# A change to a kernel

A Trainium2 kernel in Tile for eight cores. Each change is traced through the code before it is run; then its result is given, and at the end why.

## The inputs

From the reference program:

~~~python
kernel_name = 'mk_decoder_preln_d1_seqx_r4_f71488'
~~~

The reference program's inputs, by name, type and shape, before any split over the cores:

~~~text
x: bfloat16 [32, 256, 256]
ctx_1024: bfloat16 [32, 120, 256]
mask_1x1xSxS2_fk1: bfloat16 [1, 1, 256, 120]
L0_attn_Wq: bfloat16 [256, 256]
L0_attn_bq: bfloat16 [256]
L0_attn_Wk: bfloat16 [256, 256]
L0_attn_bk: bfloat16 [256]
L0_attn_Wv: bfloat16 [256, 256]
L0_attn_bv: bfloat16 [256]
L0_attn_Wo: bfloat16 [256, 256]
L0_attn_bo: bfloat16 [256]
L0_xattn_Wq: bfloat16 [256, 256]
L0_xattn_bq: bfloat16 [256]
L0_xattn_Wk: bfloat16 [256, 256]
L0_xattn_bk: bfloat16 [256]
L0_xattn_Wv: bfloat16 [256, 256]
L0_xattn_bv: bfloat16 [256]
L0_xattn_Wo: bfloat16 [256, 256]
L0_xattn_bo: bfloat16 [256]
L0_ffn_w_gate: bfloat16 [768, 256]
L0_ffn_w_up: bfloat16 [768, 256]
L0_ffn_w_down: bfloat16 [256, 768]
~~~

## The kernel

This version passes the check below. Lines that stand in the diff are not repeated here, as marked.

~~~python
# ... lines 1 to 3 stand in the diff
F32 = mybir.dt.float32
I16 = mybir.dt.int16
U16 = mybir.dt.uint16
ALU = mybir.AluOpType
ACTF = mybir.ActivationFunctionType
AX = mybir.AxisListType
CORES = ("core_a", "core_b", "hbm")
QMAX = 32767.0
def input_shard_spec():
    return {
        "x": (CORES, None, None),
        "ctx_1024": (CORES, None, None),
        "L0_ffn_w_gate": (CORES, None),
        "L0_ffn_w_up": (CORES, None),
        "L0_ffn_w_down": (CORES, None),
    }
def band_mask():
    m = np.zeros((128, 256), np.float32)
    for j in range(4):
        for o in range(64):
            own = 64 * (j % 2)
            prev = 64 * ((j + 1) % 2)
            for k in range(64):
                if k <= o:
                    m[own + k, 64 * j + o] = 1.0
# ... lines 29 to 105 stand in the diff
    gai_ap = yflat[:, 0:6144].bitcast(I16).rearrange("p (u n) -> p u n", u=6)
    g2_ap = yflat[:, 6144:12288].rearrange("p (u n) -> p u n", u=6)
    x3T = yflat[:, 12288:14336].rearrange("p (k n) -> p k n", k=2)
# ... lines 109 to 341 stand in the diff
        for q, pap in enumerate(parts):
            nc.vector.tensor_reduce(col[:, q:q + 1], pap, axis=AX.X, op=ALU.max)
# ... lines 344 to 351 stand in the diff
        pb = pg.tile([128, 16], F32, name="pgb")
        nc.tensor.matmul(pb[:], lhsT=onesrow[:], rhs=recv[i][:].rearrange("p r f -> p (r f)"), start=True, stop=True)
        g = T([128, n], F32, f"gmax{i}")
        nc.vector.tensor_reduce(g[:], pb[:].rearrange("p (r f) -> p f r", f=2)[:, 0:n, :], axis=AX.X, op=ALU.max)
        return g
    def scalar_chain(g, prior, nm):
        s = T([128, 1], F32, "s" + nm)
        inv = T([128, 1], F32, "i" + nm)
        if prior is None:
            nc.vector.tensor_scalar(s[:], g, 1.0 / QMAX, 1e-12, ALU.mult, ALU.max)
            nc.vector.reciprocal(inv[:], s[:])
            return s, inv
        fl = T([128, 1], F32, "f" + nm)
        nc.vector.reciprocal(fl[:], prior)
        nc.vector.tensor_scalar(fl[:], fl[:], 1e-12, None, ALU.mult)
        nc.vector.tensor_scalar(s[:], g, 1.0 / QMAX, fl[:], ALU.mult, ALU.max)
        nc.vector.reciprocal(inv[:], s[:])
        real = T([128, 1], F32, "r" + nm)
        nc.vector.tensor_tensor(real[:], s[:], prior, ALU.mult)
        return real, inv
    g0 = gmax(0, [pmax[:]])
    s_x, inv_x = scalar_chain(g0[:, 0:1], None, "x")
    xi = xi_ap
    xq = T([128, 2, 1024], BF, "xq")
    for th in range(2):
        sl = slice(th * 512, th * 512 + 512)
        nc.vector.tensor_scalar(xi[:, :, sl], x3T[:, :, sl], inv_x[:], None, ALU.mult)
        nc.vector.tensor_copy(xq[:, :, sl], xi[:, :, sl])
    up = T([128, 6, 1024], BF, "up")
# ... lines 381 to 388 stand in the diff
                wap = W2[:, wi * 12 + k * 6 + u, :, :].rearrange("p r i -> p (r i)")
                for th in range(2):
# ... lines 391 to 426 stand in the diff
        sl = slice(th * 256, th * 256 + 256)
        nc.vector.tensor_scalar(upi[:, :, sl], oo[:, :, sl], inv_o[:], None, ALU.mult)
        nc.vector.tensor_copy(oq[:, :, sl], upi[:, :, sl])
    for b in range(NB):
        pm = pf.tile([128, 2, 512], F32, name="ff")
        for t in range(2):
            for u in range(6):
# ... lines 434 to 440 stand in the diff
        eng = nc.sync if r % 2 else nc.scalar
        eng.dma_start(out=out[r * 4:(r + 1) * 4].rearrange("b (t p) d -> p b t d", p=128),
                      in_=yall[:, r, :].rearrange("p (b t d) -> p b t d", b=4, t=2))
    es.close()
~~~

## The check

Each version is built for the chip and then run in the instruction-level simulator with its race detector on. The run must end, and the outputs must be finite and agree with the reference within bounds. A version can fail by a data race, a semaphore race, a deadlock, NaN or inf, wrong values, a read of memory that it has not written, or a refusal by the build. The simulator fills memory that was never written with NaN and refuses most reads of bytes that still belong to an earlier tile. Tile gives a tile its slot at its first write; tiles of one tag take their slots in the order in which the code first writes them, while other ready work may be reordered; a deadlock over slots is found when the kernel is built.

## Change 1, to the kernel above

~~~diff
--- before.py
+++ after.py
@@ -1,3 +1,5 @@
+from contextlib import ExitStack
+import ml_dtypes
 import numpy as np
 from concourse import mybir, bass
 BF = mybir.dt.bfloat16
@@ -29,77 +31,92 @@
                 elif j > 0:
                     m[prev + k, 64 * j + o] = 1.0
     return m
+WARM = 2
+class Slots:
+    def __init__(self, tiles):
+        self.free = list(tiles)
+    def get(self):
+        while not self.free:
+            yield
+        return self.free.pop(0)
+    def put(self, t):
+        self.free.append(t)
+def drain(gen):
+    for _ in gen:
+        pass
 def kernel(tc, ins, outs):
     nc = tc.nc
     out = outs[0]
     NB, S, D, S2, H = 4, 256, 256, 120, 16
-    tab = np.zeros((128, 128 + 256), np.float32)
+    p = np.arange(128)
+    tab = np.zeros((128, 384), np.float32)
     tab[:, 0:128] = np.eye(128)
-    tab[:, 128:384] = band_mask()
-    table = nc.inline_tensor(tab, name="consts_tab")
-    p = np.arange(128)
-    tab2 = np.zeros((128, 128 + 2), np.float32)
+    tab[:, 128:384] = 1.0 - band_mask()
+    table = nc.inline_tensor(tab.astype(ml_dtypes.bfloat16), name="consts_tab")
+    tab2 = np.zeros((128, 130), np.float32)
     tab2[:, 0:128] = np.eye(128)
-    tab2[:, 128] = (p % 32 < 16)
-    tab2[:, 129] = (p % 32 >= 16)
+    tab2[:, 128] = p % 32 < 16
+    tab2[:, 129] = p % 32 >= 16
     table2 = nc.inline_tensor(tab2, name="consts_tab2")
-    from contextlib import ExitStack
     es = ExitStack()
     pool = es.enter_context(tc.sbuf_pool(name="persist", bufs=1))
     def T(shape, dt, name):
         return pool.tile(shape, dt, name=name)
-    xs = []
-    for b in range(NB):
-        t = T([128, 2, D], BF, f"x{b}")
-        nc.sync.dma_start(out=t[:], in_=ins["x"][b].rearrange("(t p) d -> p t d", p=128))
-        xs.append(t)
+    xall = T([128, NB, 2, D], BF, "xall")
+    nc.sync.dma_start(out=xall[:, 0], in_=ins["x"][0].rearrange("(t p) d -> p t d", p=128))
     cst = T([128, 384], BF, "cst")
-    nc.gpsimd.dma_start(cst[:], table[:])
+    nc.scalar.dma_start(cst[:], table[:])
     cst2 = T([128, 130], F32, "cst2")
-    nc.scalar.dma_start(cst2[:], table2[:])
-    ident = cst[:, 0:128]
-    band = cst[:, 128:384]
-    ident32 = cst2[:, 0:128]
-    even = cst2[:, 128:129]
-    odd = cst2[:, 129:130]
+    nc.gpsimd.dma_start(cst2[:], table2[:])
+    ident, band = cst[:, 0:128], cst[:, 128:384]
+    ident32, even, odd = cst2[:, 0:128], cst2[:, 128:129], cst2[:, 129:130]
     W = {}
-    for i, n in enumerate(["L0_attn_Wq", "L0_attn_Wk", "L0_attn_Wv", "L0_attn_Wo",
-                           "L0_xattn_Wq", "L0_xattn_Wk", "L0_xattn_Wv", "L0_xattn_Wo"]):
-        t = T([128, 2, D], BF, "w" + n)
-        eng = nc.scalar if i % 2 else nc.sync
-        eng.dma_start(out=t[:], in_=ins[n][:, :].rearrange("(k p) d -> p k d", p=128))
-        W[n] = t
-    bias_names = ["L0_attn_bq", "L0_attn_bk", "L0_attn_bv", "L0_xattn_bq", "L0_xattn_bk", "L0_xattn_bv"]
-    braw = T([128, 6, 2], BF, "braw")
-    for i, n in enumerate(bias_names):
-        nc.gpsimd.dma_start(braw[:, i, :], ins[n][:].rearrange("(k p) -> p k", p=128))
-    bias = T([128, 6, 2], F32, "bias")
-    nc.vector.tensor_copy(bias[:], braw[:])
-    bo = {}
-    for n in ["L0_attn_bo", "L0_xattn_bo"]:
-        t = T([128, D], BF, "bb" + n)
-        nc.gpsimd.dma_start(t[:], ins[n][:].partition_broadcast(128))
-        bo[n] = t
-    ctxs = []
-    for b in range(NB):
-        t = T([S2, D], BF, f"ctx{b}")
-        nc.scalar.dma_start(out=t[:], in_=ins["ctx_1024"][b])
-        ctxs.append(t)
+    def load_w(eng, n):
+        W[n] = T([128, 2, D], BF, "w" + n)
+        eng.dma_start(out=W[n][:], in_=ins[n][:, :].rearrange("(k p) d -> p k d", p=128))
+    braw = T([128, 4, 2], BF, "braw")
+    def load_b(eng, i, n):
+        eng.dma_start(braw[:, i, :], ins[n][:].rearrange("(k p) -> p k", p=128))
+    borow = T([1, 2, D], BF, "borow")
+    load_w(nc.scalar, "L0_attn_Wq")
+    load_w(nc.sync, "L0_attn_Wk")
+    load_b(nc.scalar, 0, "L0_attn_bq")
+    load_w(nc.sync, "L0_attn_Wv")
+    nc.sync.dma_start(out=xall[:, 1:4], in_=ins["x"][1:4].rearrange("b (t p) d -> p b t d", p=128))
+    load_b(nc.scalar, 1, "L0_attn_bv")
+    load_w(nc.sync, "L0_attn_Wo")
+    nc.scalar.dma_start(borow[:, 0, :], ins["L0_attn_bo"][:].unsqueeze(0))
+    ctxs = T([S2, NB, D], BF, "ctxs")
+    nc.sync.dma_start(out=ctxs[:], in_=ins["ctx_1024"][:].rearrange("b s d -> s b d"))
+    load_w(nc.scalar, "L0_xattn_Wk")
+    load_w(nc.sync, "L0_xattn_Wv")
     mk = T([128, 2, S2], BF, "mk")
     nc.sync.dma_start(mk[:], ins["mask_1x1xSxS2_fk1"][0, 0].rearrange("(t p) k -> p t k", p=128))
+    load_w(nc.sync, "L0_xattn_Wq")
+    load_b(nc.gpsimd, 2, "L0_xattn_bq")
+    load_b(nc.gpsimd, 3, "L0_xattn_bv")
+    nc.gpsimd.dma_start(borow[:, 1, :], ins["L0_xattn_bo"][:].unsqueeze(0))
+    load_w(nc.sync, "L0_xattn_Wo")
     wgu = T([96, 2, D], BF, "wgu")
-    nc.scalar.dma_start(wgu[:, 0, :], ins["L0_ffn_w_gate"][:, :])
-    nc.scalar.dma_start(wgu[:, 1, :], ins["L0_ffn_w_up"][:, :])
+    nc.sync.dma_start(wgu[:, 0, :], ins["L0_ffn_w_gate"][:, :])
+    nc.sync.dma_start(wgu[:, 1, :], ins["L0_ffn_w_up"][:, :])
     wdn = T([32, 768], BF, "wdn")
-    nc.scalar.dma_start(wdn[:], ins["L0_ffn_w_down"][:, :])
-    mh = T([128, 1], F32, "mhalf")
+    nc.sync.dma_start(wdn[:], ins["L0_ffn_w_down"][:, :])
+    mh = T([128, 2], F32, "mhalf")
     nc.gpsimd.memset(mh[:], -0.5)
     onesrow = T([1, 128], F32, "onesrow")
     nc.gpsimd.memset(onesrow[:], 1.0)
+    onesb = T([1, 128], BF, "onesb")
+    nc.gpsimd.memset(onesb[:], 1.0)
+    onescol = T([128, 1], F32, "onescol")
+    nc.gpsimd.memset(onescol[:], 1.0)
+    bias = T([128, 4, 2], F32, "bias")
     wsh = T([128, 576], BF, "wsh")
     WG = T([128, 8, 576], BF, "WG")
     recv = [T([1, 8, 2], F32, f"recv{i}") for i in range(4)]
     snd = [T([1, 2], F32, f"snd{i}") for i in range(4)]
+    for i in (0, 2, 3):
+        nc.gpsimd.memset(snd[i][:], 0.0)
     yT = T([128, 2048], BF, "ysend")
     yall = T([128, 8, 2048], BF, "yall")
     yflat = yall[:].rearrange("p r f -> p (r f)")
@@ -109,233 +126,394 @@
     xi_ap = yflat[:, 14336:16384].bitcast(I16).rearrange("p (k n) -> p k n", k=2)
     cc = es.enter_context(tc.collective(replica_groups=[list(range(8))],
                                         shared_outs=[WG[:], *[r[:] for r in recv], yall[:]], sems=6))
+    x2a = T([128, NB, 2, D], BF, "x2a")
+    rall = T([128, 2, NB, 2, 2, 8], F32, "rall")
+    pmax = T([128, NB], F32, "pmax")
     ps = ExitStack()
-    psc = ps.enter_context(tc.psum_pool(name="psc", bufs=2))
-    pmm = ps.enter_context(tc.psum_pool(name="pmm", bufs=2))
-    pav = ps.enter_context(tc.psum_pool(name="pav", bufs=2))
-    work = es.enter_context(tc.sbuf_pool(name="work", bufs=2))
-    def mmt(shape, dt):
-        return pmm.tile(shape, dt, name="mm")
+    ap = ps.enter_context(tc.sbuf_pool(name="attn", bufs=1))
+    pp = ps.enter_context(tc.psum_pool(name="pp", bufs=1))
+    SC = Slots([pp.tile([128, 2, 512], F32, name=f"sc{i}") for i in range(2)])
+    MM = Slots([pp.tile([128, 512], F32, name=f"mm{i}") for i in range(2)])
+    AV = Slots([pp.tile([128, 512], F32, name=f"av{i}") for i in range(2)])
+    PT = Slots([ap.tile([128, 2, 2, 256], BF, name=f"P{i}") for i in range(6)])
     def lpbq(src, P, n, outap, nm):
         nb = n // 32
         s3 = src.rearrange("p (b k) -> p b k", k=32)
-        amax = T([P, nb], F32, nm + "am")
+        amax = ap.tile([P, nb], F32, name=nm + "am")
         nc.vector.tensor_reduce(amax[:], s3, axis=AX.X, op=ALU.max, apply_absolute_value=True)
-        sc = T([P, nb], F32, nm + "sc")
+        sc = ap.tile([P, nb], F32, name=nm + "sc")
         nc.vector.tensor_scalar(sc[:], amax[:], 1.0 / 7.0, 1e-12, ALU.mult, ALU.max)
-        inv = T([P, nb], F32, nm + "inv")
+        inv = ap.tile([P, nb], F32, name=nm + "inv")
         nc.vector.reciprocal(inv[:], sc[:])
-        q = T([P, n], F32, nm + "q")
+        yield
+        q = ap.tile([P, n], F32, name=nm + "q")
         nc.gpsimd.tensor_tensor(q[:].rearrange("p (b k) -> p b k", k=32), s3,
                                 inv[:].unsqueeze(2).to_broadcast([P, nb, 32]), ALU.mult)
-        qi = T([P, n], I16, nm + "qi")
-        nc.gpsimd.tensor_scalar(qi[:], q[:], 7.0, -8.0, ALU.min, ALU.max)
-        nc.vector.tensor_tensor(outap.rearrange("p (b k) -> p b k", k=32), qi[:].rearrange("p (b k) -> p b k", k=32),
+        qi = ap.tile([P, n], I16, name=nm + "qi")
+        yield
+        nc.vector.tensor_scalar(qi[:], q[:], 7.0, -8.0, ALU.min, ALU.max)
+        yield
+        nc.gpsimd.tensor_tensor(outap.rearrange("p (b k) -> p b k", k=32), qi[:].rearrange("p (b k) -> p b k", k=32),
                                 sc[:].unsqueeze(2).to_broadcast([P, nb, 32]), ALU.mult)
-    wguq = T([96, 512], BF, "wguq")
-    wdnq = T([32, 768], BF, "wdnq")
-    lpbq(wgu[:].rearrange("p a d -> p (a d)"), 96, 512, wguq[:], "gu")
-    lpbq(wdn[:], 32, 768, wdnq[:], "dn")
-    pt = mmt([128, 1024], BF)
-    for a in range(4):
-        nc.tensor.transpose(pt[:, a * 96:(a + 1) * 96], wguq[:, a * 128:(a + 1) * 128], ident[0:96, 0:96])
-    nc.vector.tensor_copy(wsh[:, 0:384], pt[:, 0:384])
-    pt = mmt([128, 1024], BF)
-    wd4 = wdnq[:].rearrange("p (r u i) -> p u r i", r=8, u=6)
-    wdp = T([32, 6, 128], BF, "wdp")
-    nc.gpsimd.tensor_copy(wdp[:].rearrange("p u (r i) -> p u r i", r=8), wd4)
-    for u in range(6):
-        nc.tensor.transpose(pt[:, u * 32:(u + 1) * 32], wdp[:, u, :], ident[0:32, 0:32])
-    nc.vector.tensor_copy(wsh[:, 384:576], pt[:, 0:192])
-    winc = cc.remote_dma_broadcast_einops(WG[:], wsh[:], remote_sem=cc.sems[0], repeat="R p f -> S p R f")
-    negI = T([S2, S2], BF, "negI")
-    nc.scalar.mul(negI[:], ident[0:S2, 0:S2], -4.0e9)
-    maskT = T([S2, S], BF, "maskT")
-    pt = mmt([128, 1024], BF)
-    for t in range(2):
-        nc.tensor.transpose(pt[0:S2, t * 128:(t + 1) * 128], mk[:, t, :], ident)
-    nc.vector.tensor_copy(maskT[:], pt[0:S2, 0:256])
-    ctxT = T([128, 2, NB * S2], BF, "ctxT")
-    for b in range(NB):
-        pt = mmt([128, 1024], BF)
-        for k in range(2):
-            nc.tensor.transpose(pt[:, k * 120:(k + 1) * 120], ctxs[b][:, k * 128:(k + 1) * 128], ident[0:S2, 0:S2])
-        nc.vector.tensor_copy(ctxT[:, :, b * S2:(b + 1) * S2], pt[:, 0:240].rearrange("p (k s) -> p k s", k=2))
-    def evac_k(dst_e, dst_o, src, bk):
-        nc.vector.tensor_scalar(dst_e, src, bk, even, ALU.add, ALU.mult)
-        nc.vector.tensor_scalar(dst_o, src, bk, odd, ALU.add, ALU.mult)
-    KX = T([128, 2, 2, NB * S2], BF, "KX")
-    for c in range(2):
-        pm = mmt([128, 512], F32)
-        for k in range(2):
-            nc.tensor.matmul(pm[:, 0:480], lhsT=W["L0_xattn_Wk"][:, k, c * 128:(c + 1) * 128], rhs=ctxT[:, k, :],
-                             start=(k == 0), stop=(k == 1))
-        evac_k(KX[:, c, 0, :], KX[:, c, 1, :], pm[:, 0:480], bias[:, 4, c:c + 1])
-    VX = []
-    for b in range(NB):
-        v = T([S2, H, 17], BF, f"VX{b}")
-        pm = mmt([128, 512], F32)
-        for k in range(2):
-            nc.tensor.matmul(pm[0:S2, 0:256], lhsT=ctxT[:, k, b * S2:(b + 1) * S2], rhs=W["L0_xattn_Wv"][:, k, :],
-                             start=(k == 0), stop=(k == 1))
-        nc.gpsimd.memset(v[:, :, 16:17], 1.0)
-        nc.scalar.copy(v[:, :, 0:16], pm[0:S2, 0:256].rearrange("p (h d) -> p h d", h=H))
-        VX.append(v)
-    def ln_stats(src_tiles, nm):
-        mv = work.tile([128, 2, 2], F32, name="mv" + nm)
-        st = work.tile([128, 2, 6], F32, name="st" + nm)
+        yield
+    for i in range(20):
+        nc.tensor.matmul(AV.free[i % 2][:, 0:384], lhsT=ident, rhs=cst[:], start=True, stop=True)
+    state = {}
+    negI = ap.tile([128, 128], BF, name="negI")
+    nc.vector.tensor_scalar(negI[:], ident, -4.0e9, None, ALU.mult)
+    def ffn_weights():
+        wguq = ap.tile([96, 512], BF, name="wguq")
+        wdnq = ap.tile([32, 768], BF, name="wdnq")
+        yield from lpbq(wgu[:].rearrange("p a d -> p (a d)"), 96, 512, wguq[:], "gu")
+        yield from lpbq(wdn[:], 32, 768, wdnq[:], "dn")
+        m = yield from MM.get()
+        pt = m[:].bitcast(BF)
+        for a in range(4):
+            nc.tensor.transpose(pt[:, a * 96:(a + 1) * 96], wguq[:, a * 128:(a + 1) * 128], ident[0:96, 0:96])
+        nc.vector.tensor_copy(wsh[:, 0:384], pt[:, 0:384])
+        MM.put(m)
+        yield
+        wdp = ap.tile([32, 6, 128], BF, name="wdp")
+        nc.gpsimd.tensor_copy(wdp[:].rearrange("p u (r i) -> p u r i", r=8),
+                              wdnq[:].rearrange("p (r u i) -> p u r i", r=8, u=6))
+        m = yield from MM.get()
+        pt = m[:].bitcast(BF)
+        for u in range(6):
+            nc.tensor.transpose(pt[:, u * 32:(u + 1) * 32], wdp[:, u, :], ident[0:32, 0:32])
+        nc.vector.tensor_copy(wsh[:, 384:576], pt[:, 0:192])
+        MM.put(m)
+        state["winc"] = cc.remote_dma_broadcast_einops(WG[:], wsh[:], remote_sem=cc.sems[0], repeat="R p f -> S p R f")
+    maskT = ap.tile([S2, S], BF, name="maskT")
+    KX = ap.tile([128, 2, 2, NB * S2], BF, name="KX")
+    VX = ap.tile([S2, NB, H, 17], BF, name="VX")
+    bos = ap.tile([1, 2, D], BF, name="bos")
+    bosb = ap.tile([128, 2, D], BF, name="bosb")
+    def bias_rows():
+        nc.vector.tensor_copy(bias[:], braw[:])
+        for i, wo in enumerate(("L0_attn_Wo", "L0_xattn_Wo")):
+            m = yield from MM.get()
+            for k in range(2):
+                nc.tensor.matmul(m[0:1, 0:256], lhsT=braw[:, 2 * i + 1, k:k + 1], rhs=W[wo][:, k, :],
+                                 start=(k == 0), stop=False)
+            nc.tensor.matmul(m[0:1, 0:256], lhsT=onesb[:, 0:1], rhs=borow[:, i, :], start=False, stop=True)
+            nc.vector.tensor_copy(bos[:, i, :], m[0:1, 0:256])
+            nc.tensor.matmul(m[:, 256:512], lhsT=onesb[:], rhs=bos[:, i, :], start=True, stop=True)
+            nc.vector.tensor_copy(bosb[:, i, :], m[:, 256:512])
+            MM.put(m)
+            yield
+        state["bos"] = True
+    def cross_kv():
+        nc.gpsimd.memset(VX[:, :, :, 16:17], 1.0)
+        ctxT = ap.tile([128, 2, NB * S2], BF, name="ctxT")
+        for b in range(NB):
+            m = yield from MM.get()
+            pt = m[:].bitcast(BF)
+            for k in range(2):
+                nc.tensor.transpose(pt[:, k * 120:(k + 1) * 120], ctxs[:, b, k * 128:(k + 1) * 128], ident[0:S2, 0:S2])
+            nc.vector.tensor_copy(ctxT[:, :, b * S2:(b + 1) * S2], pt[:, 0:240].rearrange("p (k s) -> p k s", k=2))
+            MM.put(m)
+            yield
+        m = yield from MM.get()
+        pt = m[:].bitcast(BF)
         for t in range(2):
-            nc.vector.bn_stats(st[:, t, :], src_tiles[:, t, :])
-            nc.vector.bn_aggr(mv[:, t, :], st[:, t, :])
-        ve = work.tile([128, 2], F32, name="ve" + nm)
-        nc.vector.tensor_scalar(ve[:], mv[:, :, 1], 1e-5, None, ALU.add)
-        rs = work.tile([128, 2], F32, name="rs" + nm)
-        nc.gpsimd.tensor_tensor(rs[:], ve[:], mh[:].to_broadcast([128, 2]), ALU.pow)
-        return mv, rs
-    def ln_T(src, dst):
-        mv, rs = ln_stats(src, "a")
-        xn = work.tile([128, 2, D], BF, name="xn")
+            nc.tensor.transpose(pt[0:S2, t * 128:(t + 1) * 128], mk[:, t, :], ident)
+        nc.vector.tensor_copy(maskT[:], pt[0:S2, 0:256])
+        MM.put(m)
+        yield
+        for c in range(2):
+            m = yield from MM.get()
+            for k in range(2):
+                nc.tensor.matmul(m[:, 0:480], lhsT=W["L0_xattn_Wk"][:, k, c * 128:(c + 1) * 128], rhs=ctxT[:, k, :],
+                                 start=(k == 0), stop=(k == 1))
+            evac_k(KX[:, c, 0, :], KX[:, c, 1, :], m[:, 0:480])
+            MM.put(m)
+            yield
+        for bp in range(2):
+            m = yield from MM.get()
+            for bi in range(2):
+                b = 2 * bp + bi
+                for k in range(2):
+                    nc.tensor.matmul(m[0:S2, bi * 256:(bi + 1) * 256], lhsT=ctxT[:, k, b * S2:(b + 1) * S2],
+                                     rhs=W["L0_xattn_Wv"][:, k, :], start=(k == 0), stop=(k == 1))
+            nc.scalar.copy(VX[:, 2 * bp:2 * bp + 2, :, 0:16], m[0:S2, :].rearrange("p (b h d) -> p b h d", b=2, h=H))
+            MM.put(m)
+            yield
+        state["kv"] = True
+    def evac_k(dst_e, dst_o, src):
+        nc.vector.tensor_scalar(dst_e, src, even, None, ALU.mult)
+        nc.vector.tensor_scalar(dst_o, src, odd, None, ALU.mult)
+    def ln(bt, src, dst):
+        nc_v = nc.vector
         for t in range(2):
-            nc.vector.tensor_scalar(xn[:, t, :], src[:, t, :], mv[:, t, 0:1], rs[:, t:t + 1], ALU.subtract, ALU.mult)
-        pt = mmt([128, 2, 512], BF)
+            nc_v.bn_stats(bt["st"][:, t, :], src[:, t, :])
+            nc_v.bn_aggr(bt["mv"][:, t, :], bt["st"][:, t, :])
+        nc_v.tensor_scalar(bt["ve"][:], bt["mv"][:, :, 1], 1e-5, None, ALU.add)
+        nc.gpsimd.tensor_tensor(bt["rs"][:], bt["ve"][:], mh[:], ALU.pow)
+        yield
+        for t in range(2):
+            nc_v.tensor_scalar(dst[:, t, :], src[:, t, :], bt["mv"][:, t, 0:1], bt["rs"][:, t:t + 1],
+                               ALU.subtract, ALU.mult)
+        yield
+    def transposed(src, dst, eng):
+        m = yield from MM.get()
+        pt = m[:].bitcast(BF).rearrange("p (k n) -> p k n", k=2)
         for t in range(2):
             for k in range(2):
-                nc.tensor.transpose(pt[:, k, t * 128:(t + 1) * 128], xn[:, t, k * 128:(k + 1) * 128], ident)
-        nc.vector.tensor_copy(dst, pt[:, :, 0:256])
-    def proj_T(w, rhs, c, N):
-        pm = mmt([128, 512], F32)
+                nc.tensor.transpose(pt[:, k, t * 128:(t + 1) * 128], src[:, t, k * 128:(k + 1) * 128], ident)
+        eng(dst, pt[:, :, 0:256])
+        MM.put(m)
+        yield
+    def proj(w, rhs, c):
+        m = yield from MM.get()
         for k in range(2):
-            nc.tensor.matmul(pm[:, 0:N], lhsT=w[:, k, c * 128:(c + 1) * 128], rhs=rhs[:, k, :],
+            nc.tensor.matmul(m[:, 0:256], lhsT=w[:, k, c * 128:(c + 1) * 128], rhs=rhs[:, k, :],
                              start=(k == 0), stop=(k == 1))
-        return pm[:, 0:N]
-    rall = T([128, 2, NB, 2, H], F32, "rall")
-    def finish_attn(b, which, O, bv, Wo, resid, dst):
-        aoT = work.tile([128, 2, 256], BF, name="aoT")
-        pt = mmt([128, 2, 512], BF)
+        return m
+    def q_proj(bt, which):
+        for c in range(2):
+            m = yield from proj(W[("L0_attn_Wq", "L0_xattn_Wq")[which]], bt["xnT"], c)
+            nc.scalar.activation(bt["Q"][:, c, :], m[:, 0:256], ACTF.Identity, bias=bias[:, 2 * which, c:c + 1])
+            MM.put(m)
+            yield
+    def normalise(b, which, c, o, ao):
+        r = rall[:, which, b, c]
+        o4 = o[:, 0:272].rearrange("p (t h d) -> p t h d", t=2, h=8)
+        nc.vector.reciprocal(r, o4[:, :, :, 16])
+        nc.vector.tensor_tensor(ao[:, :, c * 128:(c + 1) * 128].rearrange("p t (h d) -> p t h d", h=8),
+                                o4[:, :, :, 0:16], r.unsqueeze(3).to_broadcast([128, 2, 8, 16]), ALU.mult)
+    def add_bias_row(bt, which, src):
+        nc.gpsimd.tensor_tensor(bt["xr"][:], src[:], bosb[:, which, :].unsqueeze(1).to_broadcast([128, 2, D]), ALU.add)
+    def out_proj(bt, which, dst):
+        yield from transposed(bt["ao"], bt["aoT"][:], nc.scalar.copy)
+        m = yield from MM.get()
+        wo = W[("L0_attn_Wo", "L0_xattn_Wo")[which]]
         for t in range(2):
-            r = rall[:, which, b, t, :]
-            o3 = O[t][:].rearrange("p (h d) -> p h d", d=17)
-            nc.vector.reciprocal(r, o3[:, :, 16])
-            ao = work.tile([128, D], BF, name="ao")
-            nc.vector.tensor_tensor(ao[:].rearrange("p (h d) -> p h d", h=H), o3[:, :, 0:16],
-                                    r.unsqueeze(2).to_broadcast([128, H, 16]), ALU.mult)
+            pm = m[:, t * 256:(t + 1) * 256]
+            nc.tensor.matmul(pm, lhsT=ident, rhs=bt["xr"][:, t, :], start=True, stop=False)
             for k in range(2):
-                nc.tensor.transpose(pt[:, k, t * 128:(t + 1) * 128], ao[:, k * 128:(k + 1) * 128], ident)
-        for k in range(2):
-            nc.vector.tensor_scalar(aoT[:, k, :], pt[:, k, 0:256], bv[:, k:k + 1], None, ALU.add)
-        pm = mmt([128, 2, 256], F32)
+                nc.tensor.matmul(pm, lhsT=bt["aoT"][:, k, t * 128:(t + 1) * 128], rhs=wo[:, k, :],
+                                 start=False, stop=(k == 1))
+        nc.scalar.copy(dst, m[:].rearrange("p (t d) -> p t d", t=2))
+        MM.put(m)
+        yield
+    def self_scores(bt, c, gp):
+        sc = yield from SC.get()
+        for gi in [0, 1] * WARM:
+            nc.tensor.matmul(sc[:, gi, :], lhsT=negI[:], rhs=band.unsqueeze(1).to_broadcast([128, 2, 256]),
+                             start=True, stop=False, skip_group_check=True)
+        for e in range(2):
+            for j in range(4):
+                for gi in range(2):
+                    rows = slice(32 * (2 * gp + gi), 32 * (2 * gp + gi) + 32)
+                    q0 = 64 * j if j != 1 else 0
+                    q1 = min(64 * j + 128, 256)
+                    half = 64 * (j % 2)
+                    nc.tensor.matmul(sc[half:half + 64, gi, e * 256 + q0:e * 256 + q1],
+                                     lhsT=bt["K"][rows, c, e, 64 * j:64 * j + 64], rhs=bt["Q"][rows, c, q0:q1],
+                                     start=False, stop=(e == 1 and j == 3), skip_group_check=True)
+        P = yield from PT.get()
+        nc.scalar.activation(P[:], sc[:].rearrange("p g (e q) -> p g e q", e=2), ACTF.Exp, scale=0.25)
+        SC.put(sc)
+        return P
+    def self_av(bt, c, gp, P, o):
+        o4 = o[:, 0:272].rearrange("p (t h d) -> p t h d", t=2, h=8)
+        for gi in range(2):
+            for e in range(2):
+                hh = 2 * (2 * gp + gi) + e
+                nc.tensor.matmul(o4[:, 0, hh, :], lhsT=P[:, gi, e, 0:128], rhs=bt["V"][:, 0, 8 * c + hh, :],
+                                 start=True, stop=True)
+        for gi in range(2):
+            for e in range(2):
+                hh = 2 * (2 * gp + gi) + e
+                for half, vi in ((0, 2), (64, 1)):
+                    nc.tensor.matmul(o4[half:half + 64, 1, hh, :], lhsT=P[:, gi, e, 128 + half:192 + half],
+                                     rhs=bt["V"][:, vi, 8 * c + hh, :], start=True, stop=True)
+        PT.put(P)
+    def cross_scores(b, bt, c, gp):
+        sc = yield from SC.get()
+        for gi in [0, 1] * WARM:
+            nc.tensor.matmul(sc[0:S2, gi, :], lhsT=negI[0:S2, 0:S2], rhs=maskT[:].unsqueeze(1).to_broadcast([S2, 2, 256]),
+                             start=True, stop=False, skip_group_check=True)
+        for e in range(2):
+            for gi in range(2):
+                rows = slice(32 * (2 * gp + gi), 32 * (2 * gp + gi) + 32)
+                nc.tensor.matmul(sc[0:S2, gi, e * 256:(e + 1) * 256],
+                                 lhsT=KX[rows, c, e, b * S2:(b + 1) * S2], rhs=bt["Q"][rows, c, :],
+                                 start=False, stop=(e == 1), skip_group_check=True)
+        P = yield from PT.get()
+        nc.scalar.activation(P[0:S2], sc[0:S2].rearrange("p g (e q) -> p g e q", e=2), ACTF.Exp, scale=0.25)
+        SC.put(sc)
+        return P
+    def cross_av(b, c, gp, P, o):
+        o4 = o[:, 0:272].rearrange("p (t h d) -> p t h d", t=2, h=8)
+        for gi in range(2):
+            for e in range(2):
+                hh = 2 * (2 * gp + gi) + e
+                for t in range(2):
+                    nc.tensor.matmul(o4[:, t, hh, :], lhsT=P[0:S2, gi, e, t * 128:(t + 1) * 128],
+                                     rhs=VX[:, b, 8 * c + hh, :], start=True, stop=True)
+        PT.put(P)
+    UNITS = [(0, 0), (0, 1), (1, 0), (1, 1)]
+    def fast_attention(b, bt, which):
+        Ps = {}
+        o = None
+        for i in range(5):
+            if i < 4:
+                c, gp = UNITS[i]
+                Ps[i] = yield from (self_scores(bt, c, gp) if which == 0 else cross_scores(b, bt, c, gp))
+            yield
+            if i >= 1:
+                c, gp = UNITS[i - 1]
+                if gp == 0:
+                    o = yield from AV.get()
+                if which == 0:
+                    self_av(bt, c, gp, Ps[i - 1], o)
+                else:
+                    cross_av(b, c, gp, Ps[i - 1], o)
+                if gp == 1:
+                    normalise(b, which, c, o, bt["ao"])
+                    AV.put(o)
+    def safe_attention(b, bt, which, sw):
+        nk = S if which == 0 else S2
+        for c in range(2):
+            o = yield from AV.get()
+            o4 = o[:, 0:272].rearrange("p (t h d) -> p t h d", t=2, h=8)
+            for hh in range(8):
+                g, e = hh // 2, hh % 2
+                rows = slice(32 * g, 32 * g + 32)
+                for t in range(2):
+                    sc = yield from SC.get()
+                    key = bt["K"][rows, c, e, :] if which == 0 else KX[rows, c, e, b * S2:(b + 1) * S2]
+                    nc.tensor.matmul(sc[:, 0, 0:nk], lhsT=bt["Q"][rows, c, t * 128:(t + 1) * 128], rhs=key,
+                                     start=True, stop=True)
+                    s, s2, pr = sw["s"], sw["s2"], sw["p"]
+                    if which == 0:
+                        nc.vector.tensor_copy(s2[:, 0:nk], sc[:, 0, 0:nk])
+                        nc.gpsimd.affine_select(s[:, 0:nk], s2[:, 0:nk], pattern=[[-1, nk]], compare_op=ALU.is_ge,
+                                                fill=-4.0e30, base=128 * t, channel_multiplier=1)
+                        nc.gpsimd.affine_select(s2[:, 0:nk], s[:, 0:nk], pattern=[[1, nk]], compare_op=ALU.is_ge,
+                                                fill=-4.0e30, base=63 - 128 * t, channel_multiplier=-1)
+                    else:
+                        nc.vector.scalar_tensor_tensor(s2[:, 0:nk], mk[:, t, :], -4.0e9, sc[:, 0, 0:nk], ALU.mult, ALU.add)
+                    SC.put(sc)
+                    nc.vector.tensor_reduce(sw["m"][:], s2[:, 0:nk], axis=AX.X, op=ALU.max)
+                    nc.vector.tensor_scalar(sw["m"][:], sw["m"][:], -0.25, None, ALU.mult)
+                    nc.scalar.activation(pr[:, 0:nk], s2[:, 0:nk], ACTF.Exp, bias=sw["m"][:], scale=0.25)
+                    m = yield from MM.get()
+                    pt = m[:].bitcast(BF)
+                    kts = [(0, 128), (128, 256)] if which == 0 else [(0, S2)]
+                    for i, (k0, k1) in enumerate(kts):
+                        nc.tensor.transpose(pt[0:k1 - k0, i * 128:(i + 1) * 128], pr[:, k0:k1], ident)
+                        nc.vector.tensor_copy(sw["pT"][0:k1 - k0, i, :], pt[0:k1 - k0, i * 128:(i + 1) * 128])
+                    MM.put(m)
+                    for i, (k0, k1) in enumerate(kts):
+                        vv = bt["V"][:, i, 8 * c + hh, :] if which == 0 else VX[:, b, 8 * c + hh, :]
+                        nc.tensor.matmul(o4[:, t, hh, :], lhsT=sw["pT"][0:k1 - k0, i, :], rhs=vv,
+                                         start=(i == 0), stop=(i == len(kts) - 1))
+            normalise(b, which, c, o, bt["ao"])
+            AV.put(o)
+    def batch(b, bt, safe=None):
+        xb = xall[:, b]
+        yield from ln(bt, xb, bt["xn"])
+        yield from transposed(bt["xn"], bt["xnT"][:], nc.vector.tensor_copy)
+        while "bos" not in state:
+            yield
+        add_bias_row(bt, 0, xb)
+        yield from q_proj(bt, 0)
+        for c in range(2):
+            m = yield from proj(W["L0_attn_Wk"], bt["xnT"], c)
+            evac_k(bt["K"][:, c, 0, :], bt["K"][:, c, 1, :], m[:, 0:256])
+            MM.put(m)
+            yield
+        V = bt["V"]
+        m = yield from MM.get()
         for t in range(2):
             for k in range(2):
-                nc.tensor.matmul(pm[:, t, :], lhsT=aoT[:, k, t * 128:(t + 1) * 128], rhs=Wo[:, k, :],
-                                 start=(k == 0), stop=(k == 1))
-        nc.vector.tensor_tensor(dst, pm[:], resid, ALU.add)
-    x1s, x2s = [], []
-    for b in range(NB):
-        xb = work.tile([128, 2, D], BF, name="xb")
-        nc.gpsimd.tensor_tensor(xb[:], xs[b][:], bo["L0_attn_bo"][:].unsqueeze(1).to_broadcast([128, 2, D]), ALU.add)
-        xnT = work.tile([128, 2, 256], BF, name="xnT")
-        ln_T(xs[b], xnT[:])
-        Q = work.tile([128, 2, 256], BF, name="Q")
-        K = work.tile([128, 2, 2, 256], BF, name="K")
-        for c in range(2):
-            pq = proj_T(W["L0_attn_Wq"], xnT, c, 256)
-            nc.scalar.activation(Q[:, c, :], pq, ACTF.Identity, bias=bias[:, 0, c:c + 1])
-            pk = proj_T(W["L0_attn_Wk"], xnT, c, 256)
-            evac_k(K[:, c, 0, :], K[:, c, 1, :], pk, bias[:, 1, c:c + 1])
-        V = work.tile([128, 3, H, 17], BF, name="V")
-        pm = mmt([128, 2, 256], F32)
-        for t in range(2):
-            for k in range(2):
-                nc.tensor.matmul(pm[:, t, :], lhsT=xnT[:, k, t * 128:(t + 1) * 128], rhs=W["L0_attn_Wv"][:, k, :],
-                                 start=(k == 0), stop=(k == 1))
-        nc.gpsimd.memset(V[:, :, :, 16:17], 1.0)
-        nc.scalar.copy(V[:, 0:2, :, 0:16], pm[:].rearrange("p t (h d) -> p t h d", h=H))
+                nc.tensor.matmul(m[:, t * 256:(t + 1) * 256], lhsT=bt["xnT"][:, k, t * 128:(t + 1) * 128],
+                                 rhs=W["L0_attn_Wv"][:, k, :], start=(k == 0), stop=(k == 1))
+        nc.scalar.copy(V[:, 0:2, :, 0:16], m[:].rearrange("p (t h d) -> p t h d", t=2, h=H))
+        MM.put(m)
         nc.gpsimd.tensor_copy(V[0:64, 2, :, :], V[0:64, 1, :, :])
         nc.gpsimd.tensor_copy(V[64:128, 2, :, :], V[64:128, 0, :, :])
-        O = [pav.tile([128, 272], F32, name="O") for _ in range(2)]
-        for c in range(2):
-            for gp in range(2):
-                sc = psc.tile([128, 2, 512], F32, name="sc")
-                for e in range(2):
-                    for j in range(4):
-                        for gi in range(2):
-                            g = 2 * gp + gi
-                            rows = slice(32 * g, 32 * g + 32)
-                            q0 = 64 * j if j != 1 else 0
-                            q1 = min(64 * j + 128, 256)
-                            half = 64 * (j % 2)
-                            nc.tensor.matmul(sc[half:half + 64, gi, e * 256 + q0:e * 256 + q1],
-                                             lhsT=K[rows, c, e, 64 * j:64 * j + 64], rhs=Q[rows, c, q0:q1],
-                                             start=True, stop=True)
-                P = work.tile([128, 2, 2, 256], BF, name="P")
-                nc.scalar.activation(P[:], sc[:].rearrange("p g (e q) -> p g e q", e=2), ACTF.Exp, scale=0.25)
-                nc.vector.tensor_tensor(P[:].rearrange("p g e q -> p (g e) q"), P[:].rearrange("p g e q -> p (g e) q"),
-                                        band.unsqueeze(1).to_broadcast([128, 4, 256]), ALU.mult)
-                for gi in range(2):
-                    for e in range(2):
-                        h = 8 * c + 2 * (2 * gp + gi) + e
-                        for j in range(4):
-                            vi = (0, 0, 2, 1)[j]
-                            half = 64 * (j % 2)
-                            nc.tensor.matmul(O[j // 2][half:half + 64, h * 17:h * 17 + 17],
-                                             lhsT=P[:, gi, e, 64 * j:64 * j + 64], rhs=V[:, vi, h, :],
-                                             start=True, stop=True)
-        x1 = work.tile([128, 2, D], BF, name="x1")
-        finish_attn(b, 0, O, bias[:, 2, :], W["L0_attn_Wo"], xb[:], x1[:])
-        x1s.append(x1)
-        xb2 = work.tile([128, 2, D], BF, name="xb2")
-        nc.gpsimd.tensor_tensor(xb2[:], x1[:], bo["L0_xattn_bo"][:].unsqueeze(1).to_broadcast([128, 2, D]), ALU.add)
-        xnT2 = work.tile([128, 2, 256], BF, name="xnT2")
-        ln_T(x1, xnT2[:])
-        Q2 = work.tile([128, 2, 256], BF, name="Q2")
-        for c in range(2):
-            pq = proj_T(W["L0_xattn_Wq"], xnT2, c, 256)
-            nc.scalar.activation(Q2[:, c, :], pq, ACTF.Identity, bias=bias[:, 3, c:c + 1])
-        O = [pav.tile([128, 272], F32, name="O") for _ in range(2)]
-        for c in range(2):
-            for gp in range(2):
-                sc = psc.tile([128, 2, 512], F32, name="sc")
-                for gi in range(2):
-                    nc.tensor.matmul(sc[0:S2, gi, :], lhsT=negI[:], rhs=maskT[:].unsqueeze(1).to_broadcast([S2, 2, 256]),
-                                     start=True, stop=False, skip_group_check=True)
-                for e in range(2):
-                    for gi in range(2):
-                        g = 2 * gp + gi
-                        rows = slice(32 * g, 32 * g + 32)
-                        nc.tensor.matmul(sc[0:S2, gi, e * 256:(e + 1) * 256],
-                                         lhsT=KX[rows, c, e, b * S2:(b + 1) * S2], rhs=Q2[rows, c, :],
-                                         start=False, stop=(e == 1), skip_group_check=True)
-                P = work.tile([128, 2, 2, 256], BF, name="P")
-                nc.scalar.activation(P[0:S2], sc[0:S2].rearrange("p g (e q) -> p g e q", e=2), ACTF.Exp, scale=0.25)
-                for gi in range(2):
-                    for e in range(2):
-                        h = 8 * c + 2 * (2 * gp + gi) + e
-                        for t in range(2):
-                            nc.tensor.matmul(O[t][:, h * 17:h * 17 + 17],
-                                             lhsT=P[0:S2, gi, e, t * 128:(t + 1) * 128], rhs=VX[b][:, h, :],
-                                             start=True, stop=True)
-        x2 = T([128, 2, D], BF, f"x2{b}")
-        finish_attn(b, 1, O, bias[:, 5, :], W["L0_xattn_Wo"], xb2[:], x2[:])
-        x2s.append(x2)
-    cc.wait_inc(cc.sems[0], winc, acquire=[WG[:]])
+        yield
+        yield from (safe_attention(b, bt, 0, safe) if safe else fast_attention(b, bt, 0))
+        yield from out_proj(bt, 0, bt["x1"][:])
+        yield from ln(bt, bt["x1"], bt["xn"])
+        yield from transposed(bt["xn"], bt["xnT"][:], nc.vector.tensor_copy)
+        while "kv" not in state:
+            yield
+        add_bias_row(bt, 1, bt["x1"])
+        yield from q_proj(bt, 1)
+        yield from (safe_attention(b, bt, 1, safe) if safe else fast_attention(b, bt, 1))
+        yield from out_proj(bt, 1, x2a[:, b])
+        yield from ln(bt, x2a[:, b], bt["xn"])
+        nc.vector.tensor_reduce(pmax[:, b:b + 1], bt["xn"][:].rearrange("p t d -> p (t d)"), axis=AX.X, op=ALU.max,
+                                apply_absolute_value=True)
+        yield from transposed(bt["xn"], x3T[:, :, b * 256:(b + 1) * 256], nc.scalar.copy)
+    def batch_tiles(b):
+        bt = {}
+        for n, shape, dt in (("st", [128, 2, 6], F32), ("mv", [128, 2, 2], F32), ("ve", [128, 2], F32),
+                             ("rs", [128, 2], F32), ("xn", [128, 2, D], BF), ("xnT", [128, 2, 256], BF),
+                             ("Q", [128, 2, 256], BF), ("K", [128, 2, 2, 256], BF), ("V", [128, 3, H, 17], BF),
+                             ("ao", [128, 2, D], BF), ("aoT", [128, 2, 256], BF), ("x1", [128, 2, D], BF),
+                             ("xr", [128, 2, D], BF)):
+            bt[n] = ap.tile(shape, dt, name=f"{n}_{b}")
+        nc.gpsimd.memset(bt["V"][:, :, :, 16:17], 1.0)
+        return bt
+    bts = [batch_tiles(b) for b in range(NB)]
+    STAGGER = 11
+    pending = [(0, batch(0, bts[0])), (3, bias_rows()), (5, cross_kv()), (14, ffn_weights())]
+    pending += [(STAGGER * b, batch(b, bts[b])) for b in range(1, NB)]
+    tick, active = 0, []
+    while pending or active:
+        active += [g for t0, g in pending if t0 <= tick]
+        pending = [(t0, g) for t0, g in pending if t0 > tick]
+        active = [g for g in active if next(g, "end") != "end"]
+        tick += 1
+    rflat = rall[:].rearrange("p a b c t h -> p (a b c t h)")
+    ok = T([128, 256], F32, "ok")
+    okc = T([128, 1], F32, "okc")
+    nc.vector.tensor_scalar(ok[:], rflat, 1e-35, None, ALU.is_gt)
+    nc.vector.scalar_tensor_tensor(ok[:], rflat, 1e30, ok[:], ALU.is_lt, ALU.mult)
+    nc.vector.tensor_reduce(okc[:], ok[:], axis=AX.X, op=ALU.add)
+    m = MM.free.pop(0)
+    nc.tensor.matmul(m[0:1, 0:1], lhsT=okc[:], rhs=onescol[:], start=True, stop=True)
+    flag = T([1, 1], mybir.dt.int32, "flag")
+    nc.vector.tensor_scalar(flag[:], m[0:1, 0:1], 128.0 * 256 - 0.5, None, ALU.is_lt)
+    MM.put(m)
+    bad = nc.values_load(flag[:], min_val=0, max_val=1)
+    with tc.If(bad > 0):
+        with tc.sbuf_pool(name="safe", bufs=1) as sp:
+            sw = {"s": sp.tile([128, 256], F32, name="ss"), "s2": sp.tile([128, 256], F32, name="ss2"),
+                  "p": sp.tile([128, 256], BF, name="sp"), "pT": sp.tile([128, 2, 128], BF, name="spT"),
+                  "m": sp.tile([128, 1], F32, name="sm")}
+            for b in range(NB):
+                drain(batch(b, bts[b], sw))
+    cc.wait_inc(cc.sems[0], state["winc"], acquire=[WG[:]])
     W2 = T([128, 24, 8, 16], BF, "W2")
     nc.gpsimd.tensor_copy(W2[:], WG[:, :, 0:384].rearrange("p r (a i) -> p a r i", i=16))
-    pmax = T([128, NB], F32, "pmax")
-    for b in range(NB):
-        mv, rs = ln_stats(x2s[b], "c")
-        xn = work.tile([128, 2, D], BF, name="xn3")
-        for t in range(2):
-            nc.vector.tensor_scalar(xn[:, t, :], x2s[b][:, t, :], mv[:, t, 0:1], rs[:, t:t + 1], ALU.subtract, ALU.mult)
-        nc.vector.tensor_reduce(pmax[:, b:b + 1], xn[:].rearrange("p t d -> p (t d)"), axis=AX.X, op=ALU.max,
-                                apply_absolute_value=True)
-        pt = mmt([128, 2, 512], BF)
-        for t in range(2):
-            for k in range(2):
-                nc.tensor.transpose(pt[:, k, t * 128:(t + 1) * 128], xn[:, t, k * 128:(k + 1) * 128], ident)
-        nc.scalar.copy(x3T[:, :, b * 256:(b + 1) * 256], pt[:, :, 0:256])
     ps.close()
+    pool = es.enter_context(tc.sbuf_pool(name="ffn", bufs=1))
+    work = es.enter_context(tc.sbuf_pool(name="work", bufs=2))
     pf = es.enter_context(tc.psum_pool(name="pf", bufs=3))
     pg = es.enter_context(tc.psum_pool(name="pg", bufs=1))
+    class Fold:
+        def __init__(self, nm):
+            self.r = T([128, 1024], BF, "fold" + nm)
+            self.first = None
+            self.n = 0
+        def add(self, ap_):
+            t = self.r if self.n == 0 else work.tile([128, 1024], BF, name="absv")
+            nc.vector.tensor_scalar(t[:].bitcast(I16), ap_.bitcast(I16), 0x7FFF, None, ALU.bitwise_and)
+            if self.n:
+                nc.vector.tensor_tensor(self.r[:], self.r[:], t[:], ALU.max)
+            self.n += 1
+        def done(self):
+            w = 512
+            while w >= 128:
+                nc.vector.tensor_tensor(self.r[:, 0:w], self.r[:, 0:w], self.r[:, w:2 * w], ALU.max)
+                w //= 2
+            return self.r[:, 0:128]
     def gmax(i, parts):
         n = len(parts)
         col = T([128, n], F32, f"gcol{i}")
@@ -344,8 +522,6 @@
         pt = pg.tile([1, 512], F32, name="pgt")
         for q in range(n):
             nc.tensor.transpose(pt[0:1, q * 128:(q + 1) * 128], col[:, q:q + 1], ident32)
-        if n == 1:
-            nc.gpsimd.memset(snd[i][:], 0.0)
         nc.vector.tensor_reduce(snd[i][:, 0:n], pt[0:1, 0:n * 128].rearrange("p (q k) -> p q k", q=n), axis=AX.X, op=ALU.max)
         inc = cc.remote_dma_broadcast_einops(recv[i][:], snd[i][:], remote_sem=cc.sems[1 + i], repeat="R p f -> S p R f")
         cc.wait_inc(cc.sems[1 + i], inc, acquire=[recv[i][:]])
@@ -381,8 +557,8 @@
     ga = T([128, 6, 1024], BF, "ga")
     accs = []
     for wi, dst in ((1, up), (0, ga)):
-        acc = T([128, 6], F32, f"acc{wi}")
-        accs.append(acc)
+        fold = Fold(f"up{wi}")
+        accs.append(fold)
         for u in range(6):
             pm = pf.tile([128, 2, 512], F32, name="ff")
             for k in range(2):
@@ -391,36 +567,36 @@
                     nc.tensor.matmul(pm[:, th, :], lhsT=wap, rhs=xq[:, k, th * 512:(th + 1) * 512],
                                      start=(k == 0), stop=(k == 1))
             nc.scalar.copy(dst[:, u, :], pm[:].rearrange("p a b -> p (a b)"))
-            nc.vector.tensor_reduce(acc[:, u:u + 1], dst[:, u, :], axis=AX.X, op=ALU.max, apply_absolute_value=True)
-    g1 = gmax(1, [accs[0][:], accs[1][:]])
+            fold.add(dst[:, u, :])
+    g1 = gmax(1, [accs[0].done(), accs[1].done()])
     s_u, inv_u = scalar_chain(g1[:, 0:1], s_x[:], "u")
     s_g, inv_g = scalar_chain(g1[:, 1:2], s_x[:], "g")
     upi = T([128, 6, 1024], I16, "upi")
     gai = gai_ap
     g2 = g2_ap
-    acc2 = T([128, 6], F32, "acc2")
+    acc2 = Fold("a2")
     for u in range(6):
         nc.vector.tensor_scalar(gai[:, u, :], ga[:, u, :], inv_g[:], None, ALU.mult)
-        sf = work.tile([128, 1024], F32, name="sf")
+        sf = work.tile([128, 1024], BF, name="sf")
         nc.scalar.activation(sf[:], gai[:, u, :], ACTF.Sigmoid, scale=s_g[:])
         sgu = work.tile([128, 1024], U16, name="sgu")
         nc.vector.tensor_scalar(sgu[:], sf[:], 65536.0, None, ALU.mult)
         nc.vector.tensor_tensor(g2[:, u, :], gai[:, u, :], sgu[:], ALU.mult)
-        nc.vector.tensor_reduce(acc2[:, u:u + 1], g2[:, u, :], axis=AX.X, op=ALU.max, apply_absolute_value=True)
+        acc2.add(g2[:, u, :])
         nc.vector.tensor_scalar(upi[:, u, :], up[:, u, :], inv_u[:], None, ALU.mult)
-    gm2 = gmax(2, [acc2[:]])
+    gm2 = gmax(2, [acc2.done()])
     sg16 = T([128, 1], F32, "sg16")
     nc.vector.tensor_scalar(sg16[:], s_g[:], 1.0 / 65536.0, None, ALU.mult)
     s_2, inv_2 = scalar_chain(gm2[:, 0:1], sg16[:], "2")
     s_2u = T([128, 1], F32, "s2u")
     nc.vector.tensor_tensor(s_2u[:], s_2[:], s_u[:], ALU.mult)
     oo = up
-    acc3 = T([128, 6], F32, "acc3")
+    acc3 = Fold("a3")
     for u in range(6):
         nc.vector.tensor_scalar(gai[:, u, :], g2[:, u, :], inv_2[:], None, ALU.mult)
         nc.vector.tensor_tensor(oo[:, u, :], gai[:, u, :], upi[:, u, :], ALU.mult)
-        nc.vector.tensor_reduce(acc3[:, u:u + 1], oo[:, u, :], axis=AX.X, op=ALU.max, apply_absolute_value=True)
-    gm3 = gmax(3, [acc3[:]])
+        acc3.add(oo[:, u, :])
+    gm3 = gmax(3, [acc3.done()])
     s_o, inv_o = scalar_chain(gm3[:, 0:1], s_2u[:], "o")
     oq = ga
     for th in range(4):
@@ -434,7 +610,7 @@
                 nc.tensor.matmul(pm[:, t, 0:256], lhsT=oq[:, u, b * 256 + t * 128:b * 256 + (t + 1) * 128],
                                  rhs=WG[:, :, 384 + 32 * u:384 + 32 * u + 32], start=(u == 0), stop=(u == 5))
         nc.vector.scalar_tensor_tensor(yT[:, b * 512:(b + 1) * 512].rearrange("p (t d) -> p t d", t=2), pm[:, :, 0:256],
-                                       s_o[:], x2s[b][:], ALU.mult, ALU.add)
+                                       s_o[:], x2a[:, b], ALU.mult, ALU.add)
     inc = cc.remote_dma_broadcast_einops(yall[:], yT[:], remote_sem=cc.sems[5], repeat="R p f -> S p R f")
     cc.wait_inc(cc.sems[5], inc, acquire=[yall[:]])
     for r in range(8):
~~~

### Trace

1. Hunks in order.
- Imports: `ExitStack`, `ml_dtypes`.
- Setup: `Slots`; `tab` holds `1.0 - band_mask()` as bf16; x, ctx and biases become merged tiles `xall`, `ctxs`, `braw`, `borow`; bk is dropped.
- Constants: `mh` is [128,2]; `snd` memsets move to the top.
- Attention: bufs=1 pools `ap` and `pp`, tiles recycled in Python by `SC`, `MM`, `AV`, `PT`; generators run by a tick loop; mask added on TensorE; a `flag` and a `tc.If` safe path.
- FFN: `T` is rebound to pool "ffn"; `Fold` replaces the abs reduces; `sf` becomes bf16; `x2a` replaces `x2s`.

2. Loads. `cst` is bf16 and its inline table is now bf16, so the scalar-queue DMA does not cast; the Trainium skill's DMA page ties a cast to the GpSimd queue. `cst2` is F32 on both sides. `xall[:, 0]` and `xall[:, 1:4]` cover all four batches. `braw` rows 0..3 are bq, bv, xattn bq, xattn bv, all four loaded before `tensor_copy(bias[:], braw[:])`. `q_proj` reads `bias[:, 2 * which]`, rows 0 and 2; `bias_rows` reads `2 * i + 1`, rows 1 and 3. These match.

3. Are the dropped biases sound? Q·bk is constant over keys and cancels in the softmax. The weights sum to 1, so bv adds bv·Wo to every row; `bias_rows` forms bv·Wo + bo and spreads it through `onesb`. The second `start=True` in that bank, at columns 256:512, clears bits of columns 0:256, but that group has already stopped and been copied to `bos`. Closed.

4. PSUM size: `sc` 2×2 banks, `mm` 2, `av` 2, total 8. After `ps.close()`: `ff` 3×2, `pgb` 1, `pgt` 1, total 8. It fits. SBUF: persist is roughly 80 KiB, `ap` roughly 75 KiB (four batches near 11 KiB each, `PT` 12 KiB), and "ffn" plus "work" replace `ap` with roughly 60 KiB. That is far below 208 KiB.

5. Can the Python slots starve? If two batches hold an `AV` slot and one P each while wanting another P, and two more hold two P each while wanting `AV`, all six `PT` slots are gone and the tick loop never ends. Ticks by hand: batch 0 runs `ln` at 0 and 1, transposes at 2, then waits for "bos". `bias_rows` runs at 3 and 4 and sets the key at 5, after batch 0's turn, so batch 0 resumes at 6: Q 6,7; K 8,9; V 10; self scores from 11; the last `self_av` and the transpose at 16; output 17; ln 18,19; transpose 20; Q 21,22; cross scores from 23, ending at 28.

6. Batch 1 starts at 11: self scores from 19, last AV at 24; cross from 31. Batch 2 starts at 22: self from 30. Batch 3 is eleven ticks later still. At most two attentions overlap, so at most four P and two `AV` slots are held. `cross_kv` starts at 5 and sets "kv" at 14, before tick 21. Every `MM.get` is matched by `MM.put` before the next yield, and so is every `SC.get` while `PT` has a slot. The starvation state is not reached.

7. Do reused tiles race? Each slot is one Tile tile with a bufs=1 tag of its own, and every reuse is an ordinary write after read on that tile, which Tile orders. `m[:].bitcast(BF)` is a view of the same tile.

8. Self mask. Each bank `gi` is written by `negI`·`band` over 128 partitions and 512 columns with `start=True`, twice because `WARM = 2`; the second overwrites with equal data. Then `start=False` adds: half 0 gets columns 0:128 (j=0) and 128:256 (j=2); half 64 gets 0:192 (j=1) and 192:256 (j=3). Every column is covered once per e. The stop falls only on j=3, in partitions 64..127; the PSUM page says `last_mm` has no observable effect, and the group check is skipped. Masked scores sit near -1e9 after the scale, so exp gives 0.

9. Do row tiles collide? Bank `gi` receives 32-row matmuls only from row tile `2 * gp + gi`; the other head group goes to the other bank. The mask matmul uses all rows, so it is not a second row tile able to run beside them. Closed by `sc[..., gi, ...]`.

10. `self_av`: queries 0..127 see blocks 0 and 1, which is `V[:, 0]`. Queries 128..191 see block 2 in half 0 and block 1 in half 64, which is `V[:, 2]` as the two gpsimd copies build it. Queries 192..255 see blocks 2 and 3, `V[:, 1]`. Loop pairs `((0, 2), (64, 1))` agree. Ones columns come from the memset in `batch_tiles`. In `o`, 2·8·17 = 272 columns.

11. `out_proj`: the group for t=0 finishes before t=1's `start=True` clears the bank's bits, so no partial sum is lost. The residual enters through `ident` and `xr`, bf16 as before.

12. Flag: `rall` has 2·4·2·2·8 = 256 values per partition; 128·256 = 32768, exact in fp32. The flag is 0 when the sum is not below 32767.5, so the `If` is skipped for sane denominators. `MM.free.pop(0)` finds both slots free. In the safe path, `scalar_tensor_tensor` has one PSUM input and GpSimd touches only SBUF, so operands are legal. No collective is inside it.

13. Collective parts: `state["winc"]` is set by `ffn_weights`, which the loop exhausts. `snd` 0, 2, 3 are memset early and `snd[1]` gets both columns (n=2). `yall` scratch is read last by `oo`, which feeds `acc3` and round 3, and every core's final send follows round 3.

14. `lpbq`: `qi` is now clipped and converted on VectorE, where `xi` is already converted; the i16×fp32 product moves to GpSimd, SBUF only. `wdp` follows `wdnq`.

15. `Fold`: the first `add` writes `self.r`, later ones write `absv`. `done` folds 512, 256, 128, and returns columns 0:128 for `tensor_reduce` into `gcol`. The mask `0x7FFF` clears the bf16 sign if the integer reaches the lane as raw bits, as the Trainium skill's page on raw-bit mode describes; how the builder encodes the literal is not printed. `accs[0]` is up and `accs[1]` gate, as `g1` expects.

16. `sf` in bf16: relative rounding is about 2^-9. Sigmoid rounds to 1.0 above about 6.2, giving 65536 for a U16. The fp32 form meets this above about 12. The Trainium skill does not say whether the cast saturates; if it does, the error is one part in 65536. With layer-normed inputs and ordinary weights such gates are rare.

17. Weighing: no fault is certain. Residual risks are the bf16 sigmoid, the bitwise immediate, and builder acceptance of the `If` path. The riskiest new access is the recycled `SC` bank under accumulation, closed by `start=True` on the mask matmul, which covers all partitions used. The forecast is a pass.

Verdict before the run: it passes the check (chance of passing: 77 in 100).

### Result

The version passed the check.

## Why change 1 passed

A near version read memory that it had not written, or went out of bounds:

~~~text
concourse.bass_interp.WorkerFailure: Worker process crashed during simulation: 1 (exit code 1), 2 (exit code 1), 3 (exit code 1), 4 (exit code 1), 5 (exit code 1), 6 (exit code 1), 7 (exit code 1), 8 (exit code 1)
Worker 1 raised RuntimeError: Attempt to read data for sbuf tensor bosb_191 (id: 54) accessed memory that's uninitialized
(The other workers' errors are in this exception's `raised`, and on stderr.)
~~~

From that version to this one:

~~~diff
--- before.py
+++ after.py
@@ -32,4 +32,5 @@
                     m[prev + k, 64 * j + o] = 1.0
     return m
+WARM = 2
 class Slots:
     def __init__(self, tiles):
@@ -156,4 +157,6 @@
                                 sc[:].unsqueeze(2).to_broadcast([P, nb, 32]), ALU.mult)
         yield
+    for i in range(20):
+        nc.tensor.matmul(AV.free[i % 2][:, 0:384], lhsT=ident, rhs=cst[:], start=True, stop=True)
     state = {}
     negI = ap.tile([128, 128], BF, name="negI")
@@ -199,4 +202,5 @@
             MM.put(m)
             yield
+        state["bos"] = True
     def cross_kv():
         nc.gpsimd.memset(VX[:, :, :, 16:17], 1.0)
@@ -235,4 +239,5 @@
             MM.put(m)
             yield
+        state["kv"] = True
     def evac_k(dst_e, dst_o, src):
         nc.vector.tensor_scalar(dst_e, src, even, None, ALU.mult)
@@ -294,5 +299,5 @@
     def self_scores(bt, c, gp):
         sc = yield from SC.get()
-        for gi in range(2):
+        for gi in [0, 1] * WARM:
             nc.tensor.matmul(sc[:, gi, :], lhsT=negI[:], rhs=band.unsqueeze(1).to_broadcast([128, 2, 256]),
                              start=True, stop=False, skip_group_check=True)
@@ -327,5 +332,5 @@
     def cross_scores(b, bt, c, gp):
         sc = yield from SC.get()
-        for gi in range(2):
+        for gi in [0, 1] * WARM:
             nc.tensor.matmul(sc[0:S2, gi, :], lhsT=negI[0:S2, 0:S2], rhs=maskT[:].unsqueeze(1).to_broadcast([S2, 2, 256]),
                              start=True, stop=False, skip_group_check=True)
@@ -412,4 +417,6 @@
         yield from ln(bt, xb, bt["xn"])
         yield from transposed(bt["xn"], bt["xnT"][:], nc.vector.tensor_copy)
+        while "bos" not in state:
+            yield
         add_bias_row(bt, 0, xb)
         yield from q_proj(bt, 0)
@@ -434,4 +441,6 @@
         yield from ln(bt, bt["x1"], bt["xn"])
         yield from transposed(bt["xn"], bt["xnT"][:], nc.vector.tensor_copy)
+        while "kv" not in state:
+            yield
         add_bias_row(bt, 1, bt["x1"])
         yield from q_proj(bt, 1)
~~~

The easiest place to break is `bosb`, read in `add_bias_row` by `batch` but written by another generator, `bias_rows`. Tile derives a dependency from the order in which Python issues instructions, so a read issued before its write waits for nothing.

The tick loop runs batch 0 ahead of `bias_rows` within each tick. Batch 0 spends ticks 0 and 1 on `ln` and tick 2 on the transposes. `bias_rows` is admitted at tick 3, writes row 0 then and row 1 at tick 4, and sets `state["bos"]` at tick 5.

With `while "bos" not in state:`, batch 0 resumes at tick 6, after both rows and the `bias` copy have been issued. Tile then orders the reads after them.

The near version lacks that loop; the other lines that differ, the warm-up and repeated mask matmuls and the "kv" wait, do not touch `bosb`. There batch 0 issues `add_bias_row(bt, 0, xb)` at tick 3, ahead of the first write of `bosb`. The message names `bosb_191` as uninitialized, though not the reader; the GpSimd add in `add_bias_row` is the only line that reads `bosb`. `q_proj` would also read `bias` at tick 3 before `tensor_copy(bias[:], braw[:])` is issued; no run shows that. Later batches start at tick 11 or after, so only batch 0 was early.

The deciding rule is the generators' issue order in the code; the message confirms the unwritten read.

On a chip. No chip run of this version is shown, and a pass in the simulator leaves that open.

The trace in hindsight. Step 5 decided it: batch 0 waits for "bos", the key is set at 5, and the read comes at 6. That count is right, but step 5 used it for slot starvation and never asked who writes `bosb` before `add_bias_row`. Step 17 named the `SC` bank as the riskiest access instead, so the real risk was closed only in passing.

Step 15 left the encoding of `0x7FFF` open and step 16 the U16 cast; the pass settles the first for the simulator and these inputs only. Whether any gate was large enough to reach the U16 limit is not shown, so the second stays open. Whether the `tc.If` arm was taken is not shown.

To carry over. When a change interleaves generators that share tiles, list each tile written by one and read by another, and count ticks, including the order within a tick, to show that every write of what is read is issued before the read.
